# A change to a kernel

A Trainium2 kernel in raw Bass. Each change is traced through the code before it is run; then its result is given, and at the end why.

## The inputs

From the reference program:

~~~python
kernel_name = 'mk_recurrent_d4_jaxref_r8_f1b6e8'
~~~

The reference program's inputs, by name, type and shape:

~~~text
L0_attn_x: float32 [8, 512, 128]
L0_attn_Wq: float32 [128, 128]
L0_attn_Wk: float32 [128, 128]
L0_attn_Wv: float32 [128, 128]
L0_attn_Wbeta: float32 [128, 16]
L0_attn_Wg: float32 [128, 128]
L0_attn_Wout: float32 [128, 128]
L0_attn_ln_g: float32 [128]
L0_attn_ln_b: float32 [128]
L0_ffn_cn_w1: float32 [128, 128]
L0_ffn_cn_b1: float32 [128]
L0_ffn_cn_w2: float32 [128, 64]
L0_ffn_cn_b2: float32 [64]
L0_ffn_cn_w3: float32 [64, 32]
L0_ffn_cn_b3: float32 [32]
L0_ffn_cn_w4: float32 [32, 1]
L0_ffn_cn_b4: float32 [1]
L0_ffn_gc_w1: float32 [128, 64]
L0_ffn_gc_b1: float32 [64]
L0_ffn_gc_w2: float32 [64, 32]
L0_ffn_gc_b2: float32 [32]
L0_ffn_gc_w3: float32 [32, 1]
L0_ffn_gc_b3: float32 [1]
L0_ffn_adaptive_range: float32 [1]
L1_attn_ln_w: float32 [2, 128]
L1_attn_ln_b: float32 [2, 128]
L1_attn_Wk: float32 [2, 128, 128]
L1_attn_Wv: float32 [2, 128, 128]
L1_attn_Wr: float32 [2, 128, 128]
L1_attn_Wo: float32 [2, 128, 128]
L1_ffn_wqkv: float32 [2, 128, 1536]
L1_ffn_q_scale: float32 [2, 64]
L1_ffn_k_scale: float32 [2, 64]
L1_ffn_wo: float32 [2, 512, 128]
L1_ffn_ln_g: float32 [2, 128]
L1_ffn_ln_b: float32 [2, 128]
L1_ffn_w1: float32 [2, 128, 682]
L1_ffn_b1: float32 [2, 682]
L1_ffn_w2: float32 [2, 341, 128]
L1_ffn_b2: float32 [2, 128]
L2_attn_in_proj_w: float32 [512, 128]
L2_attn_conv_w: float32 [256, 1, 4]
L2_attn_conv_b: float32 [256]
L2_attn_x_proj_w: float32 [96, 256]
L2_attn_dt_proj_w: float32 [256, 64]
L2_attn_dt_proj_b: float32 [256]
L2_attn_dt_ln_w: float32 [64]
L2_attn_b_ln_w: float32 [16]
L2_attn_c_ln_w: float32 [16]
L2_attn_A_log: float32 [256, 16]
L2_attn_D: float32 [256]
L2_attn_out_proj_w: float32 [128, 256]
L2_ffn_router_w: float32 [128, 4]
L2_ffn_router_b: float32 [4]
L2_ffn_w1: float32 [4, 128, 512]
L2_ffn_w3: float32 [4, 128, 512]
L2_ffn_w2: float32 [4, 512, 128]
L3_attn_Wqkv: float32 [384, 128]
L3_attn_bqkv: float32 [384]
L3_attn_q_gamma: float32 [8]
L3_attn_q_beta: float32 [8]
L3_attn_k_gamma: float32 [8]
L3_attn_k_beta: float32 [8]
L3_attn_alpha: float32 [16]
L3_attn_Wproj: float32 [128, 128]
L3_attn_bproj: float32 [128]
L3_ffn_cn_w1: float32 [128, 128]
L3_ffn_cn_b1: float32 [128]
L3_ffn_cn_w2: float32 [128, 64]
L3_ffn_cn_b2: float32 [64]
L3_ffn_cn_w3: float32 [64, 32]
L3_ffn_cn_b3: float32 [32]
L3_ffn_cn_w4: float32 [32, 1]
L3_ffn_cn_b4: float32 [1]
L3_ffn_gc_w1: float32 [128, 64]
L3_ffn_gc_b1: float32 [64]
L3_ffn_gc_w2: float32 [64, 32]
L3_ffn_gc_b2: float32 [32]
L3_ffn_gc_w3: float32 [32, 1]
L3_ffn_gc_b3: float32 [1]
L3_ffn_adaptive_range: float32 [1]
~~~

## The kernel

This version passes the check below. Parts that the changes do not touch are left out, as marked.

~~~python
from contextlib import ExitStack
import numpy as np
import concourse.bass as bass
from concourse import mybir
F32 = mybir.dt.float32
BF16 = mybir.dt.bfloat16
ALU = mybir.AluOpType
ACT = mybir.ActivationFunctionType
AX = mybir.AxisListType
B, T, D = 8, 512, 128
NT = T // 128
LN_EPS = 1e-5
NORM_SCALE = 2.0 ** 36
NORM_FLOOR = 2.0 ** -64
BIG = 1e30
H1, DH, WIN, HID = 8, 64, 64, 341
HCH = [(0, 128), (128, 128), (256, HID - 256)]
NS, R = 16, 64
NE, FCH = 4, 4
H3, D3 = 16, 8
TOPK = max(1, int(T * 0.05))
DEPTH = 2
def constants():
# ... lines 24 to 48 left out
    c["tie"] = np.repeat(np.tile(low, (1, NT)), 128, 0)
# ... lines 50 to 69 left out
    dup = lambda a: np.tile(np.concatenate([a, a], 1), (1, 2)).T
# ... lines 71 to 75 left out
def weights(a):
# ... lines 77 to 129 left out
    for n in ("gamma", "beta"):
        row = np.concatenate([np.tile(a[f"L3_attn_{p}_{n}"], H3) for p in "qk"])
# ... lines 132 to 135 left out
    return w
def packed(parts):
    out = np.zeros((128, sum(v.shape[1] for v in parts.values())), np.float32)
    at = 0
    for v in parts.values():
        out[:v.shape[0], at:at + v.shape[1]] = v
        at += v.shape[1]
    return out
class Steps:
    def __init__(self, nc, ctx, layer):
        self.nc, self.ctx, self.layer, self.all = nc, ctx, layer, {}
    def __getitem__(self, name):
        if name not in self.all:
            self.all[name] = self.ctx.enter_context(self.nc.semaphore(f"{self.layer}_{name}"))
        return self.all[name]
    def clear(self):
        engines = (self.nc.sync, self.nc.scalar, self.nc.vector, self.nc.gpsimd, self.nc.tensor)
        for n, s in enumerate(self.all.values()):
            engines[n % 5].sem_clear(s)
        self.nc.all_engine_barrier()
def build(nc, x_in, w_in, c_in, out, wcols, ccols, upto=99, probe=None):
    ctx = ExitStack()
    def sb(name, shape, c=None):
        return (c or ctx).enter_context(nc.sbuf_tensor(name, shape, F32))
    with ctx:
# ... lines 161 to 163 left out
        bank = [ctx.enter_context(nc.psum_tensor(f"bank{i}", [128, 512], F32)) for i in range(8)]
        x = sb("x", [128, T])
        xn = sb("xn", [128, T])
        hold = sb("hold", [128, 6, T])
        wk, u, qn, sg, x0, xn0 = (hold[:, i] for i in range(6))
        rot = sb("rot", [128, DEPTH * 4, T])
        pick = ctx.enter_context(nc.sbuf_tensor("pick", [96, 32], BF16))
# ... lines 171 to 173 left out
        keep = sb("keep", [128, 4, 4])
        def W(name, r=None, lo=0, n=None):
            o, rows, cols = wcols[name]
            return w_sb[0:(r or rows), o + lo:o + lo + (cols - lo if n is None else n)]
        def C(name, r=None):
            o, rows, cols = ccols[name]
            return c_sb[0:(r or rows), o:o + cols]
        def mm(o, lhsT, rhs, start=True, stop=True):
            return nc.tensor.matmul(o, lhsT, rhs, start=start, stop=stop)
        act = nc.scalar.activation
        tt, ts, stt = nc.vector.tensor_tensor, nc.vector.tensor_scalar, nc.vector.scalar_tensor_tensor
        with ExitStack() as c0:
            S = Steps(nc, c0, "setup")
# ... lines 187 to 189 left out
            with nc.Block(no_gpsimd_drain=True) as block:
                @block.sync
                def _(sp):
                    sp.dma_start(w_sb[:], w_in).then_inc(S["loaded"], 16)
                    sp.dma_start(c_sb[:], c_in[:, 0:once]).then_inc(S["loaded"], 16)
                    sp.dma_start(tables[:], c_in[:, once:]).then_inc(S["loaded"], 16)
                @block.tensor
                def _(pe):
                    pe.wait_ge(S["loaded"], 48)
                    for n, (name, part) in enumerate((name, part) for name in ("gamma", "beta") for part in range(2)):
                        r = nc.tensor.transpose(bank[0][:, 128 * n:128 * n + 128],
                                                W(f"l3_{name}", lo=128 * part, n=128), C("ident"))
                    r.then_inc(S["by_channel"], 1)
                @block.scalar
                def _(a):
                    a.wait_ge(S["loaded"], 48)
                    act(pick[:], C("pick"), ACT.Copy)
                    act(a_neg[:], W("l2_alog"), ACT.Exp).then_inc(S["exp_a"], 1)
                    act(alpha[:, 0], W("l3_alpha"), ACT.Sigmoid).then_inc(S["alpha"], 1)
                @block.vector
                def _(v):
# ... lines 211 to 220 left out
                        ts(couple[:, n, 3:4], W(f"{lay}_gc_b3"), 0.5, None, ALU.mult)
                    v.wait_ge(S["exp_a"], 1)
                    ts(a_neg[:], a_neg[:], -1.0, None, ALU.mult)
                    v.wait_ge(S["alpha"], 1)
                    ts(alpha[:, 1], alpha[:, 0], -1.0, 1.0, ALU.mult, ALU.add)
                    heads = [W(name, n=256).rearrange("p (g d) -> p g d", d=D3) for name in ("l3_qkv", "l3_bqkv")]
                    for n, w3 in enumerate(heads):
                        nc.vector.tensor_reduce(head_sum[:, n], w3, AX.X, ALU.add).then_inc(S["head_sum"], 1)
                    v.wait_ge(S["head_sum"], 2)
                    ts(head_sum[:], head_sum[:], 1.0 / D3, None, ALU.mult).then_inc(S["head_mean"], 1)
                    v.wait_ge(S["head_mean"], 1)
                    for n, w3 in enumerate(heads):
                        tt(w3, w3, head_sum[:, n, :, None].to_broadcast([128, 2 * H3, D3]), ALU.subtract)
                    v.wait_ge(S["by_channel"], 1)
                    nc.vector.tensor_copy(by_channel[:], bank[0][:, 0:512:128]).then_inc(S["by_channel_sb"], 1)
                    v.wait_ge(S["by_channel_sb"], 1)
                    for n, kept in enumerate(("quarter", "group32", "quarter", "group32")):
                        ts(keep[:, n], C(kept), by_channel[:, n:n + 1], None, ALU.mult)
            S.clear()
        def keep_clock(b, n):
            for _ in range(n):
                mm(b[:], C("ident"), xn[:])
        class Norm:
            def __init__(self, S, name, src, dst, sq, rs, banks, gain=None, shift=None):
                self.S, self.n, self.src, self.dst, self.sq, self.rs = S, name, src, dst, sq, rs
                self.xc, self.var, self.gain, self.shift = banks[0:2], banks[2:4], gain, shift
                self.halves = [(e, slice(e * T // 2, (e + 1) * T // 2)) for e in range(2)]
            def pe(self, pe):
                for e, half in self.halves:
                    mm(self.xc[e][:, 0:T // 2], C("centre"), self.src[:, half]).then_inc(self.S[self.n + "_xc"], 1)
                for e, half in self.halves:
                    pe.wait_ge(self.S[self.n + "_sq"], e + 1)
                    mm(self.var[e][:, 0:T // 2], C("mean"), self.sq[:, half]).then_inc(self.S[self.n + "_var"], 1)
            def act(self, a):
                for e, half in self.halves:
                    a.wait_ge(self.S[self.n + "_xc"], e + 1)
                    act(self.sq[:, half], self.xc[e][:, 0:T // 2], ACT.Square).then_inc(self.S[self.n + "_sq"], 1)
                for e, half in self.halves:
                    a.wait_ge(self.S[self.n + "_var"], e + 1)
                    act(self.rs[:, half], self.var[e][:, 0:T // 2], ACT.Ln, bias=C("eps5")).then_inc(self.S[self.n + "_ln"], 1)
                    a.wait_ge(self.S[self.n + "_ln"], e + 1)
                    act(self.rs[:, half], self.rs[:, half], ACT.Exp, scale=-0.5).then_inc(self.S[self.n + "_rs"], 1)
            def dve(self, v):
                done = [self.n + "_half", self.n]
                for e, half in self.halves:
# ... lines 266 to 269 left out
                    else:
                        stt(dst, xc, self.gain, rs, ALU.mult, ALU.mult).then_inc(self.S[self.n + "_g"], 1)
                if self.gain is not None:
                    for e, half in self.halves:
                        v.wait_ge(self.S[self.n + "_g"], e + 1)
                        ts(self.dst[:, half], self.dst[:, half], self.shift, None, ALU.add).then_inc(self.S[done[e]], 1)
        class Coupling:
            def __init__(self, S, lay, n, c, banks, src, relieved=False):
                self.relieved = relieved
                self.S, self.lay, self.n, self.b, self.src = S, lay, n, banks, src
                self.o = [sb(f"{lay}_cyc{k}", [128, T], c) for k in range(3)]
                self.h1, self.h2, self.h3, self.th, self.m = (
                    sb(f"{lay}_ff{k}", [128, T], c) for k in range(5))
                self.sm = sb(f"{lay}_ctx", [128, 8], c)
            def pe(self, pe):
# ... lines 285 to 294 left out
                for k in range(3):
                    src = self.src if k == 0 else self.o[k - 1][:]
                    if k:
                        yield
                    pe.wait_ge(S["gc3_tanh"] if k == 0 else S["cycle"], max(k, 1))
                    mm(b[0][:], W(lay + "_cn_w1"), src).then_inc(S["cn1"], 1)
                    mm(b[1][:], C("twist"), src).then_inc(S["twist"], 1)
# ... lines 302 to 345 left out
            def act_silu(self, a):
                a.wait_ge(self.S["cycle"], 3)
                act(self.th[:], self.o[2][:], ACT.Silu).then_inc(self.S["gate"], 1)
            def dve_context(self, v):
                S, sm = self.S, self.sm
                nc.vector.reduce_sum(sm[:, 4:5], self.src, AX.X).then_inc(S["ctx_sum"], 1)
                v.wait_ge(S["ctx_sum"], 1)
                ts(sm[:, 0:1], sm[:, 4:5], 1.0 / T, None, ALU.mult).then_inc(S["ctx"], 1)
            def dve(self, v):
# ... lines 355 to 359 left out
                v.wait_ge(S["base_a"], 1)
                stt(sm[:, 6:7], sm[:, 5:6], couple[:, n, 1:2], couple[:, n, 2:3], ALU.mult, ALU.add).then_inc(S["base_b"], 1)
                v.wait_ge(S["base_b"], 1)
                ts(sm[:, 7:8], sm[:, 6:7], 0.1, None, ALU.add).then_inc(S["base"], 1)
# ... lines 364 to 377 left out
            def gpsimd(self, g, k):
                src = self.src if k == 0 else self.o[k - 1][:]
                g.wait_ge(self.S["cycle_m"], k + 1)
                nc.gpsimd.tensor_tensor(self.o[k][:], src, self.m[:], ALU.add).then_inc(self.S["cycle"], 1)
        def layer1():
            with ExitStack() as c:
                S = Steps(nc, c, "l1")
# ... lines 385 to 397 left out
                KW = WIN + 128
                pe_ = [sb(f"l1_probs{e}", [128, 4, 256], c) for e in range(2)]
                nmax = [sb(f"l1_nmax{e}", [128, 4], c) for e in range(2)]
                NU = 2 * NT
                PW = 104
# ... lines 403 to 409 left out
                with nc.Block(no_gpsimd_drain=True) as block:
                    @block.tensor
                    def _(pe):
# ... lines 413 to 456 left out
                        def turn_outputs(i, q):
                            pe.wait_ge(S["ot"], NU * i + 2 * q + 2)
                            for g in range(4):
                                r = nc.tensor.transpose(bank[4][:, 128 * g:128 * g + 128],
                                                        ot[:, 2 * g:2 * g + 2, :].rearrange("p a d -> p (a d)"), C("ident"))
                            r.then_inc(S["oturn"], 1)
                        lx.pe(pe)
                        def time_mix(i):
                            pe.wait_ge(S["xn"] if i == 0 else S["h"], 1)
                            mm(bank[6][:], C("centre"), h[i][:]).then_inc(S["mix_xc"], 1)
                            yield
# ... lines 468 to 479 left out
                        for i in range(DEPTH):
                            pe.wait_ge(S["hs_a"], i + 1)
                            pe.wait_ge(S["hs_b"], i + 1)
                            def project(n):
                                k = 8 * i + n
                                if n >= 2:
                                    pe.wait_ge(S["t1"], k - 1)
                                    pe.wait_ge(S["t2"], k - 1)
                                mm(bank[n % 2][:], W(f"l1_qkv{i}", lo=128 * n, n=128), hs[:]).then_inc(S["pj"], 1)
                                mm(bank[2 + n % 2][:], W(f"l1_swap{i}", lo=128 * n, n=128), hs[:]).then_inc(S["px"], 1)
                            def norms(n):
                                k = 8 * i + n
                                pe.wait_ge(S["sqq"], k + 1)
                                if n >= 2:
                                    pe.wait_ge(S["rn_ln"], k - 1)
                                mm(bank[4 + n % 2][:], C("head64"), sqq[n % 2][:]).then_inc(S["ss"], 1)
# ... lines 496 to 503 left out
                            for q in range(NT):
# ... lines 505 to 511 left out
                                mm(bank[6 + q % 2][:], hs[:, 128 * q:128 * q + 128],
                                   W(f"l1_qkv{i}", lo=1024)).then_inc(S["vp"], 1)
                            pe.wait_ge(S["ones"], 2)
                            pe.wait_ge(S["rn"], 8 * (i + 1))
# ... lines 516 to 536 left out
                            for n, (o, w) in enumerate(HCH):
                                mm(bank[3 + 2 * n][0:w], W(f"l1_w1_{i}", lo=HID + o, n=w), nrm[:]).then_inc(S["gp"], 1)
                                mm(bank[2 + 2 * n][0:w], W(f"l1_w1_{i}", lo=o, n=w), nrm[:]).then_inc(S["ap"], 1)
                            for n, (o, w) in enumerate(HCH):
                                pe.wait_ge(S["gg"], 3 * i + n + 1)
# ... lines 542 to 544 left out
                    def _(a):
# ... lines 546 to 562 left out
                        for i in range(DEPTH):
# ... lines 564 to 566 left out
                            if i:
                                a.wait_ge(S["x2"], i)
                            a.wait_ge(S["xn"], 1)
                            act(hs[0:64], src[0:64], ACT.Copy).then_inc(S["hs_a"], 1)
                            def root(n):
                                k = 8 * i + n
                                a.wait_ge(S["ss"], k + 1)
                                if k >= 2:
                                    a.wait_ge(S["qk"], k - 1)
                                act(rn[n % 2][:], bank[4 + n % 2][:], ACT.Ln, scale=NORM_SCALE,
                                    bias=C("floor")).then_inc(S["rn_ln"], 1)
                                a.wait_ge(S["rn_ln"], k + 1)
                                act(rn[n % 2][:], rn[n % 2][:], ACT.Exp, scale=-0.5, bias=C("norm_back")).then_inc(S["rn"], 1)
# ... lines 580 to 590 left out
                            def fetch_v(q):
                                a.wait_ge(S["vp"], NT * i + q + 1)
                                act(vt[:, q, 0:H1, 0:DH], bank[6 + q % 2][:].rearrange("p (h d) -> p h d", d=DH),
                                    ACT.Copy).then_inc(S["vt"], 1)
                            fetch_v(0)
                            fetch_v(1)
                            def outputs_back(q):
                                a.wait_ge(S["oturn"], NT * i + q + 1)
                                act(of[:, :, 128 * q:128 * q + 128], bank[4][:].rearrange("p (g t) -> p g t", g=4),
                                    ACT.Copy).then_inc(S["of"], 1)
                            def exponent(u):
                                e, n0 = u % 2, WIN if u >= 2 else 2 * WIN
                                a.wait_ge(S["centred"], NU * i + u + 1)
                                act(pe_[e][:, :, n0:256], pe_[e][:, :, n0:256], ACT.Exp).then_inc(S["exp"], 1)
# ... lines 605 to 630 left out
                        a.wait_ge(S["x2"], DEPTH)
                        act(rs[:], xf[2][:], ACT.Silu).then_inc(S["gate"], 1)
                    @block.vector
                    def _(v):
# ... lines 635 to 640 left out
                        lx.dve(v)
                        v.wait_ge(S["xn"], 1)
                        def time_mix(i):
                            src = h[i][:]
                            yield
                            v.wait_ge(S["mix_rs"], i + 1)
                            stt(nrm[:], bank[6][:], W(f"l1_ln_w{i}"), rs[:], ALU.mult, ALU.mult).then_inc(S["mix_g"], 1)
                            v.wait_ge(S["mix_g"], i + 1)
                            ts(nrm[:], nrm[:], W(f"l1_ln_b{i}"), None, ALU.add).then_inc(S["mix"], 1)
# ... lines 650 to 663 left out
                        for i in range(DEPTH):
                            src = xf[i]
                            nc.vector.tensor_copy(hs[64:128, 1:T], src[64:128, 0:T - 1]).then_inc(S["hs_b"], 1)
                            def turn(n):
                                k = 8 * i + n
                                v.wait_ge(S["rn"], k + 1)
                                v.wait_ge(S["t3"], k + 1)
                                if n == 0 and i:
                                    v.wait_ge(S["score"], 2 * NU * i)
                                stt(qk[:, n * T:(n + 1) * T], rn[n % 2][:], 1e12, t1[n % 2][:], ALU.min,
                                    ALU.mult).then_inc(S["qk"], 1)
                            mix = time_mix(i)
                            for n in range(8):
# ... lines 677 to 680 left out
                                if k >= 2:
                                    v.wait_ge(S["qk"], k - 1)
                                tt(t1[n % 2][:], bank[n % 2][:], rot[:, table], ALU.mult).then_inc(S["t1"], 1)
                                v.wait_ge(S["px"], k + 1)
                                if k >= 2:
                                    v.wait_ge(S["t3"], k - 1)
                                tt(t2[n % 2][:], bank[2 + n % 2][:], rot[:, table + 1], ALU.mult).then_inc(S["t2"], 1)
                                if n:
                                    turn(n - 1)
                                next(mix, None)
                            turn(7)
                            def centre(u):
# ... lines 693 to 703 left out
                                v.wait_ge(S["scored"], 2 * k + 2)
                                nc.vector.tensor_reduce(nmax[e][:], pe_[e][:, :, WIN + n0:256], AX.X, ALU.max).then_inc(S["max"], 1)
                                v.wait_ge(S["max"], k + 1)
                                tt(pe_[e][:, :, WIN + n0:256], pe_[e][:, :, WIN + n0:256],
                                   nmax[e][:, :, None].to_broadcast([128, 4, KW - n0]), ALU.subtract).then_inc(S["centred"], 1)
                            def outputs(u):
                                q, e = u // 2, u % 2
                                k = NU * i + u
                                v.wait_ge(S["pv"], 2 * k + 2)
                                o = bank[6 + e][:, 0:260].rearrange("p (h d) -> p h d", d=65)
                                nc.vector.reciprocal(oinv[:, 4 * e:4 * e + 4, None], o[:, :, 64:65]).then_inc(S["oinv"], 1)
                                v.wait_ge(S["oinv"], k + 1)
                                if k >= 2:
                                    v.wait_ge(S["oturn"], NT * i + q)
                                tt(ot[:, e:H1:2], o[:, :, 0:64],
                                   oinv[:, 4 * e:4 * e + 4, None].to_broadcast([128, 4, 64]), ALU.mult).then_inc(S["ot"], 1)
# ... lines 720 to 737 left out
                            v.wait_ge(S["ffn_out"], i + 1)
                            stt(xf[i + 1][:], bank[0][:], W(f"l1_b2_{i}"), x1[:], ALU.add, ALU.add).then_inc(S["x2"], 1)
                            v.wait_ge(S["x2"], i + 1)
                        v.wait_ge(S["gate"], 1)
                        v.wait_ge(S["h"], DEPTH)
                        tt(m[:], rs[:], h[2][:], ALU.mult).then_inc(S["m"], 1)
# ... lines 744 to 746 left out
                    def _(g):
                        for k in range(8 * DEPTH):
                            g.wait_ge(S["t1"], k + 1)
                            g.wait_ge(S["t2"], k + 1)
                            nc.gpsimd.tensor_tensor(t1[k % 2][:], t1[k % 2][:], t2[k % 2][:], ALU.add).then_inc(S["t3"], 1)
                S.clear()
        def layer2():
            with ExitStack() as c:
                S = Steps(nc, c, "l2")
# ... lines 756 to 764 left out
                parts, mid = (c.enter_context(nc.sbuf_tensor("l2_" + n, [96, T], BF16)) for n in ("parts", "mid"))
# ... lines 766 to 773 left out
                with nc.Block(no_gpsimd_drain=True) as block:
                    @block.tensor
                    def _(pe):
                        lx.pe(pe)
                        pe.wait_ge(S["xn"], 1)
                        for n in range(4):
                            mm(bank[n][:], W("l2_in", lo=128 * n, n=128), xn[:]).then_inc(S["in"], 1)
                        for q in range(NT):
                            mm(bank[4][:, NE * q:NE * q + NE], xn[:, 128 * q:128 * q + 128], W("l2_router"), True, False)
# ... lines 783 to 787 left out
                            r = mm(bank[5][0:96], W("l2_xproj", lo=96 * n, n=96), u[:, n], n == 0, n == 1)
                        r.then_inc(S["xproj"], 1)
                        keep_clock(bank[7], 1)
                        pe.wait_ge(S["xsq"], 1)
                        mm(bank[6][0:96], C("rms"), xr[0:96]).then_inc(S["xms"], 1)
                        keep_clock(bank[7], 2)
                        pe.wait_ge(S["xd"], 1)
                        for n in range(2):
                            mm(bank[n][:], W("l2_dt", lo=128 * n, n=128), xd[0:64]).then_inc(S["dtp"], 1)
                        mm(bank[6][0:96], C("three"), xd[0:96]).then_inc(S["three"], 1)
                        pe.wait_ge(S["gates"], 1)
                        pe.wait_ge(S["sg"], 2)
                        pe.wait_ge(S["dtz"], 2)
                        def gather(n):
                            pe.wait_ge(S["hc"], n + 1)
                            mm(bank[6][:], C("ident"), hc[n % 2][:, 0], n == 0, n == NS - 1).then_inc(S["y"], 1)
                        def down(n):
                            pe.wait_ge(S["hg"], n + 1)
                            mm(bank[0][:], W(f"l2_w2_{n // FCH}", lo=128 * (n % FCH), n=128), hg[n % 2][:], n == 0,
                               n == NE * FCH - 1).then_inc(S["down"], 1)
                        assert NS == NE * FCH
                        pe.wait_ge(S["parts"], 3)
                        for n in range(NS):
                            e, k = n // FCH, n % FCH
                            if k == 0:
                                if e:
                                    pe.wait_ge(S["xg"], e)
                                for q in range(NT):
                                    r = mm(bank[1][:, 128 * q:128 * q + 128], gt[:, q, e:e + 1].to_broadcast([128, 128]),
                                           C("ident"))
                                r.then_inc(S["gbc"], 1)
                            if n:
                                pe.wait_ge(S["db"], n)
                            mm(bank[2][:], pick[:, n:n + 1].to_broadcast([96, 128]), parts[:]).then_inc(S["Bn"], 1)
                            if n:
                                pe.wait_ge(S["cn"], n)
                            mm(bank[3][:], pick[:, NS + n:NS + n + 1].to_broadcast([96, 128]), parts[:]).then_inc(S["Cn"], 1)
                            if n >= 2:
                                pe.wait_ge(S["silu"], n - 1)
                            mm(bank[4 + 3 * (n % 2)][:], W(f"l2_w1_{e}", lo=128 * k, n=128), xn[:]).then_inc(S["w1"], 1)
                            if n >= 2:
                                gather(n - 2)
                            if n:
                                pe.wait_ge(S["hg"], n)
                            if k == 0:
                                pe.wait_ge(S["xg"], e + 1)
                            mm(bank[5][:], W(f"l2_w3_{e}", lo=128 * k, n=128), xg[e % 2]).then_inc(S["w3"], 1)
                            if n:
                                down(n - 1)
                        gather(NS - 2)
                        gather(NS - 1)
                        down(NS - 1)
                        pe.wait_ge(S["yg"], 2)
                        for n in range(2):
                            r = mm(bank[2][:], W("l2_out", lo=128 * n, n=128), cv[:, n], n == 0, n == 1)
                        r.then_inc(S["s"], 1)
                    @block.scalar
                    def _(a):
                        nc.scalar.preload_act_table_set("natural_log_exp_and_others")
                        lx.act(a)
                        for n in range(2):
# ... lines 849 to 853 left out
                        for n in range(2):
                            a.wait_ge(S["conv"], n + 1)
                            act(u[:, n], cv[:, n], ACT.Silu).then_inc(S["u"], 1)
                        nc.scalar.preload_act_table_set("natural_log_exp_and_others")
                        a.wait_ge(S["centred"], 1)
# ... lines 859 to 865 left out
                        for n in range(2):
                            a.wait_ge(S["dtp"], n + 1)
                            act(cv[:, n], bank[n][:], ACT.Abs, bias=W("l2_dt_b", lo=n, n=1)).then_inc(S["dt_abs"], 1)
                        for n in range(2):
                            a.wait_ge(S["dt_abs"], n + 1)
                            act(cv[:, n], cv[:, n], ACT.Exp, scale=-1.0).then_inc(S["dt_exp"], 1)
                        a.wait_ge(S["three"], 1)
                        act(parts[:], bank[6][0:96], ACT.Copy).then_inc(S["parts"], 1)
                        a.wait_ge(S["dt_exp"], 1)
                        act(cv[:, 0], cv[:, 0], ACT.Ln, bias=C("one")).then_inc(S["dt_ln"], 1)
                        a.wait_ge(S["left"], 1)
                        act(mid[:], left[0:96], ACT.Copy).then_inc(S["mid"], 1)
                        a.wait_ge(S["dt_exp"], 2)
                        act(cv[:, 1], cv[:, 1], ACT.Ln, bias=C("one")).then_inc(S["dt_ln"], 1)
                        a.wait_ge(S["mid"], 1)
                        act(parts[32:64], mid[32:64], ACT.Copy).then_inc(S["parts"], 1)
                        nc.scalar.preload_act_table_set("exp_and_others")
                        def expert(n):
                            a.wait_ge(S["w1"], n + 1)
                            if n >= 2:
                                a.wait_ge(S["hg"], n - 1)
                            act(h1[n % 2][:], bank[4 + 3 * (n % 2)][:], ACT.Tanh, scale=0.5).then_inc(S["h1"], 1)
                        a.wait_ge(S["dt"], 2)
                        for n in range(NS):
                            if n:
# ... lines 891 to 900 left out
                        expert(NS - 1)
                        a.wait_ge(S["down"], NE * FCH)
                        act(rs[:], bank[0][:], ACT.Silu).then_inc(S["gate"], 1)
                    @block.vector
                    def _(v):
# ... lines 906 to 919 left out
                        l4 = bank[4][:, 0:NT * NE].rearrange("p (q e) -> p q e", e=NE)
                        nc.vector.tensor_reduce(nm[:], l4, AX.X, ALU.max).then_inc(S["lmax"], 1)
                        v.wait_ge(S["lmax"], 1)
                        tt(lg[:], l4, nm[:, :, None].to_broadcast([128, NT, NE]), ALU.subtract).then_inc(S["centred"], 1)
# ... lines 924 to 933 left out
                        v.wait_ge(S["gt"], 2)
                        v.wait_ge(S["ge"], 2)
                        tt(g3[:], g3[:], g4[:], ALU.add).then_inc(S["gt"], 1)
                        v.wait_ge(S["gt"], 3)
                        nc.vector.tensor_reduce(lg[:], g3[:], AX.X, ALU.add).then_inc(S["rank"], 1)
                        v.wait_ge(S["rank"], 1)
                        stt(gt[:], lg[:], 2.0, pw[:], ALU.is_lt, ALU.mult).then_inc(S["kept"], 1)
                        v.wait_ge(S["kept"], 1)
                        nc.vector.tensor_reduce(nm[:], gt[:], AX.X, ALU.add).then_inc(S["gsum"], 1)
                        v.wait_ge(S["gsum"], 1)
                        nc.vector.reciprocal(nm[:], nm[:]).then_inc(S["ginv"], 1)
                        v.wait_ge(S["ginv"], 1)
                        stt(gt[:], gt[:], 0.5, nm[:, :, None].to_broadcast([128, NT, NE]), ALU.mult,
                            ALU.mult).then_inc(S["gates"], 1)
                        v.wait_ge(S["xrs"], 1)
                        stt(xd[0:96], bank[5][0:96], W("l2_xln"), rs[0:96], ALU.mult, ALU.mult).then_inc(S["xd"], 1)
                        for n in range(2):
                            v.wait_ge(S["dt_abs"], n + 1)
                            ts(dt[:, n], bank[n][:], W("l2_dt_b", lo=n, n=1), None, ALU.add).then_inc(S["dtz"], 1)
                        v.wait_ge(S["parts"], 1)
                        tt(left[0:96], bank[6][0:96], parts[:], ALU.subtract).then_inc(S["left"], 1)
                        v.wait_ge(S["mid"], 1)
                        v.wait_ge(S["left"], 1)
                        tt(parts[64:96], left[64:96], mid[64:96], ALU.subtract).then_inc(S["parts"], 1)
                        for n in range(2):
                            v.wait_ge(S["dt_ln"], n + 1)
                            stt(dt[:, n], dt[:, n], 0.0, cv[:, n], ALU.max, ALU.add).then_inc(S["dt"], 1)
                        for n in range(2):
                            v.wait_ge(S["dt"], n + 1)
                            tt(du[:, n], dt[:, n], u[:, n], ALU.mult).then_inc(S["du"], 1)
                        v.wait_ge(S["du"], 2)
                        def scan(n):
                            for k in range(2):
                                v.wait_ge(S["da"], 2 * n + k + 1)
                                v.wait_ge(S["db"], n + 1)
                                if n >= 2:
                                    v.wait_ge(S["hc"], n - 1)
                                nc.vector.tensor_tensor_scan(hh[n % 2][:, k], da[n % 2][:, k], db[n % 2][:, k], 0.0,
                                                             ALU.mult, ALU.add).then_inc(S["h"], 1)
                        def expert(n):
                            v.wait_ge(S["h1"], n + 1)
                            stt(h1[n % 2][:], h1[n % 2][:], 1.0, bank[4 + 3 * (n % 2)][:], ALU.add, ALU.mult).then_inc(S["silu"], 1)
                            v.wait_ge(S["silu"], n + 1)
                            v.wait_ge(S["w3"], n + 1)
                            if n >= 2:
                                v.wait_ge(S["down"], n - 1)
                            tt(hg[n % 2][:], h1[n % 2][:], bank[5][:], ALU.mult).then_inc(S["hg"], 1)
                        for n in range(NS):
                            e = n // FCH
                            if n:
                                expert(n - 1)
                            v.wait_ge(S["Bn"], n + 1)
                            if n >= 2:
                                v.wait_ge(S["h"], 2 * n - 2)
                            tt(db[n % 2][:], du[:], bank[2][:, None, :].to_broadcast([128, 2, T]),
                               ALU.mult).then_inc(S["db"], 1)
                            if n % FCH == 0:
                                v.wait_ge(S["gbc"], e + 1)
                                if e >= 2:
                                    v.wait_ge(S["w3"], FCH * (e - 1))
                                tt(xg[e % 2], xn[:], bank[1][:], ALU.mult).then_inc(S["xg"], 1)
                            if n:
                                scan(n - 1)
                        expert(NS - 1)
                        scan(NS - 1)
                        v.wait_ge(S["y"], NS)
                        v.wait_ge(S["y1"], NS - 1)
                        for n, yn in enumerate((bank[6], y1)):
                            stt(du[:, n], u[:, n], W("l2_D", lo=n, n=1), yn[:], ALU.mult, ALU.add).then_inc(S["yd"], 1)
                        v.wait_ge(S["w3"], NE * FCH)
                        for n in range(2):
                            v.wait_ge(S["yd"], n + 1)
                            tt(cv[:, n], du[:, n], sg[:, n], ALU.mult).then_inc(S["yg"], 1)
                        v.wait_ge(S["s"], 1)
                        v.wait_ge(S["gate"], 1)
                        tt(sq[:], rs[:], bank[2][:], ALU.mult).then_inc(S["m"], 1)
                        v.wait_ge(S["m"], 1)
                        tt(x[:], x[:], sq[:], ALU.add).then_inc(S["x_new"], 1)
                    @block.gpsimd
                    def _(g):
                        for n in range(NS):
                            g.wait_ge(S["h"], 2 * n + 2)
# ... lines 1016 to 1029 left out
        def layer3():
            with ExitStack() as c:
                S = Steps(nc, c, "l3")
                t = lambda n, f=T: sb("l3_" + n, [128, f], c)
                RS, RM = 6, 4
# ... lines 1035 to 1038 left out
                G = 2 * H3
# ... lines 1040 to 1042 left out
                VW = 11
# ... lines 1044 to 1060 left out
                SC = D3 ** -0.5
                g8 = "p q (g d) -> p (q g) d"
                GH = NT * H3
                tiles = [(q, h) for q in range(NT) for h in range(H3)]
                N = len(tiles)
                FIRST = 7
                op = Opening(S, [cp.h1, cp.h2, cp.h3, cp.m, cp.o[0], cp.o[1], cp.h1, cp.h2], bank[0], bank[1], bank[2],
                             bank[6], bank[7])
                OPEN = 26
# ... lines 1070 to 1072 left out
                with nc.Block(no_gpsimd_drain=True) as block:
                    @block.sync
                    def _(sp):
                        sp.dma_start(x0, x_in[b + 1]).then_inc(S["x0"], 16)
                    @block.tensor
                    def _(pe):
                        lx.pe(pe)
                        pe.wait_ge(S["xn"], 1)
                        for q in range(NT):
                            mm(bank[q][:, 0:384], xn[:, 128 * q:128 * q + 128], W("l3_qkv")).then_inc(S["qkv"], 1)
                        keep_clock(bank[6], 2)
                        for n, part in enumerate((1, 0)):
# ... lines 1085 to 1089 left out
                        def linear_kv():
                            pe.wait_ge(S["soft"], 1)
                            pe.wait_ge(S["ones"], 1)
                            for q in range(NT):
                                r = mm(bank[6][:, 0:H3 * 9], qk2[:, 1, q], vt[:, q, 0:H3].rearrange("p h d -> p (h d)"),
                                       q == 0, q == NT - 1)
                            r.then_inc(S["kv"], 1)
                            for q in range(NT):
                                r = nc.tensor.transpose(bank[7][:, 128 * q:128 * q + 128], qk2[:, 0, q], C("ident"))
                            r.then_inc(S["qf_turn"], 1)
                        def linear_out():
                            pe.wait_ge(S["kvm"], 1)
                            pe.wait_ge(S["qft"], 1)
                            for q in range(NT):
                                r = mm(bank[6 + q // 2][:, 256 * (q % 2):256 * (q % 2) + H3 * 9],
                                       qft[:, 128 * q:128 * q + 128], kvm[:].rearrange("p h d -> p (h d)"))
                            r.then_inc(S["lin"], 1)
                        def score(n):
                            q, h = tiles[n]
                            if n >= 3:
                                pe.wait_ge(S["sc"], n - 2)
                            if q == 0:
                                pe.wait_ge(S["qm"], min(h, 3) + 1)
                                pe.wait_ge(S["km"], h // 4 + 1)
                            mm(bank[n % 3][:], qm[:, h % 4, 128 * q:128 * q + 128],
                               km[:, h // 4, :]).then_inc(S["score"], 1)
                        def values(n):
                            q, h = tiles[n]
                            pe.wait_ge(S["pt"], n + 1)
                            if h == 0 and q:
                                pe.wait_ge(S["og"], q)
                            for k in range(NT):
                                r = mm(bank[5][:, 9 * h:9 * (h + VW)], pt[n % 2][:, 128 * k:128 * k + 128],
                                       vt[:, k, h:h + VW].rearrange("p h d -> p (h d)"),
                                       k == 0, k == NT - 1)
                            r.then_inc(S["pv"], 1)
                        pe.wait_ge(S["vt"], NT)
                        pe.wait_ge(S["zeros"], 1)
                        LEAD = 5
# ... lines 1129 to 1172 left out
                            r = nc.tensor.transpose(bank[3][:, 128 * q:128 * q + 128], oo[:, q], C("ident"))
# ... lines 1174 to 1178 left out
                        def turn_out(a, n):
                            a.wait_ge(S["turned"], n + 1)
                            if n >= 2:
                                a.wait_ge(S["pv"], n - 1)
                            act(pt[n % 2][:], bank[3 + n % 2][:], ACT.Copy).then_inc(S["pt"], 1)
# ... lines 1184 to 1194 left out
                        def mask_q(r):
                            act(qm[:, r], bank[4][:], ACT.Identity, scale=keep[:, 0, r:r + 1],
                                bias=keep[:, 2, r:r + 1]).then_inc(S["qm"], 1)
                        def mask_k(g):
                            act(km[:, g], bank[5][:], ACT.Identity, scale=keep[:, 1, g:g + 1],
                                bias=keep[:, 3, g:g + 1]).then_inc(S["km"], 1)
# ... lines 1201 to 1204 left out
                        def fetch(n):
                            a.wait_ge(S["score"], n + 1)
                            if n >= RS:
                                a.wait_ge(S["kept"], n - RS + 1)
                            act(sc[n % RS][:], bank[n % 3][:], ACT.Copy).then_inc(S["sc"], 1)
                        def exponent(n):
                            q, h = tiles[n]
                            a.wait_ge(S["nmx"], n + 1)
                            if n >= RM:
                                a.wait_ge(S["pp"], n - RM + 1)
                            act(ex[n % RM][:], sc[n % RS][:], ACT.Exp, scale=SC, bias=nmx[n % RM][:],
                                accum_out=zs[:, q, h:h + 1]).then_inc(S["ex"], 1)
                        def take_outputs(q):
                            a.wait_ge(S["pv"], H3 * (q + 1))
                            if q >= 2:
                                a.wait_ge(S["os"], q - 1)
                            act(og[q % 2][:], bank[5][:, 0:H3 * 9].rearrange("p (h d) -> p h d", d=9),
                                ACT.Copy).then_inc(S["og"], 1)
# ... lines 1223 to 1271 left out
                    def _(v):
                        def outputs(v, q):
                            v.wait_ge(S["og"], q + 1)
                            v.wait_ge(S["ex"], H3 * (q + 1))
                            o9 = og[q % 2][:]
                            stt(den[:, 0, :, None], zs[:, q, :, None], 1e-8, o9[:, :, D3:9], ALU.mult, ALU.add).then_inc(S["den"], 1)
                            v.wait_ge(S["den"], 3 * q + 1)
                            nc.vector.reciprocal(den[:, 1], den[:, 0]).then_inc(S["den"], 1)
# ... lines 1280 to 1286 left out
                        lx.dve(v)
                        v.wait_ge(S["xn"], 1)
                        cp.dve_context(v)
                        def square_sums(q):
                            v.wait_ge(S["qk_sq"], q + 1)
                            nc.vector.tensor_reduce(mu[:].rearrange("p (a q g) -> p a q g", a=2, q=NT)[:, :, q],
                                                    qk2[:, :, q].rearrange("p a (g d) -> p a g d", d=D3), AX.X,
                                                    ALU.add).then_inc(S["qk_ss"], 1)
# ... lines 1295 to 1301 left out
                        for q in range(NT):
                            tt(vt[:, q, 0:H3, 0:D3], bank[q][:, 256:384].rearrange("p (h d) -> p h d", d=D3),
                               W("l3_bqkv", lo=256).rearrange("p (h d) -> p h d", d=D3), ALU.add).then_inc(S["vt"], 1)
                        q3 = qk[:].rearrange("p a q (g d) -> p (a q g) d", d=D3)
                        s3 = qk2[:].rearrange("p a q (g d) -> p (a q g) d", d=D3)
# ... lines 1307 to 1321 left out
                        def soft_centre():
                            nc.vector.tensor_reduce(mx[:], s3, AX.X, ALU.max).then_inc(S["soft_m"], 1)
                            v.wait_ge(S["soft_m"], 1)
                            tt(s3, s3, wide(mx), ALU.subtract).then_inc(S["soft_c"], 1)
                        def soft_divide():
                            v.wait_ge(S["soft_e"], 1)
                            nc.vector.tensor_reduce(mu[:], s3, AX.X, ALU.add).then_inc(S["soft_s"], 1)
                            v.wait_ge(S["soft_s"], 1)
                            nc.vector.reciprocal(mu[:], mu[:]).then_inc(S["soft_r"], 1)
                            v.wait_ge(S["soft_r"], 1)
                            tt(s3, s3, wide(mu), ALU.mult).then_inc(S["soft"], 1)
                        def mask_kv():
                            v.wait_ge(S["kv"], 1)
                            tt(kvm[:], bank[6][:, 0:H3 * 9].rearrange("p (h d) -> p h d", d=9),
                               C("headcol")[:, :, None].to_broadcast([128, H3, 9]), ALU.mult).then_inc(S["kvm"], 1)
# ... lines 1337 to 1355 left out
                        for p in range(N // 2):
                            pair = (2 * p, 2 * p + 1)
                            for n in pair:
                                v.wait_ge(S["sc"], n + 1)
                                if n >= RM:
                                    v.wait_ge(S["nmx"], n - RM + 1)
                                    v.wait_ge(S["kept"], n - RM + 1)
                                nc.vector.max(m8[n % RM][:, 0], sc[n % RS][:]).then_inc(S["top"], 1)
                            for k in range(TOPK // 8):
                                for n in pair:
# ... lines 1366 to 1369 left out
                                for n in pair:
                                    v.wait_ge(S["rest"], rests(n, k))
                                    nc.vector.max(m8[n % RM][:, k + 1], wk_[n % 2][:]).then_inc(S["top"], 1)
                            if p > 2 and (2 * p - 4) % H3 == 0:
                                outputs(v, (2 * p - 4) // H3 - 1)
# ... lines 1375 to 1404 left out
                        def smallest_exponent(n):
                            g.wait_ge(S["top"], tops(n, 0))
                            if n >= RM:
                                g.wait_ge(S["ex"], n - RM + 1)
                            nc.gpsimd.tensor_scalar(nmx[n % RM][:], m8[n % RM][:, 0, 0:1], -SC, None, ALU.mult).then_inc(S["nmx"], 1)
# ... lines 1410 to 1427 left out
        class Opening:
            def __init__(self, S, tiles, kb, qb, sums, b2, b3):
                self.S, self.kb, self.qb, self.sums, self.b2, self.b3 = S, kb, qb, sums, b2, b3
                self.sq, self.rs, self.ksq, self.qsq, self.rk, self.rq, self.kn, self.beta = tiles
            def pe(self, pe):
                S = self.S
# ... lines 1434 to 1453 left out
            def act(self, a):
                S = self.S
# ... lines 1456 to 1482 left out
            def dve(self, v):
                S = self.S
# ... lines 1485 to 1501 left out
        with ExitStack() as c0:
            S = Steps(nc, c0, "first")
# ... lines 1504 to 1506 left out
                def _(sp):
                    sp.dma_start(x0, x_in[0]).then_inc(S["x0"], 16)
                @block.tensor
                def _(pe):
                    for _ in op.pe(pe):
                        pass
                @block.scalar
                def _(a):
                    for _ in op.act(a):
                        pass
                @block.vector
                def _(v):
                    for _ in op.dve(v):
                        pass
            S.clear()
        with nc.Fori(0, B) as b:
            with ExitStack() as c:
                S = Steps(nc, c, "l0")
# ... lines 1525 to 1538 left out
                    def _(sp):
                        sp.dma_start(out[b], x[:]).then_inc(S["out"], 16)
                        sp.wait_ge(S["out"], 16)
                    @block.tensor
                    def _(pe):
                        def gather(i):
                            pe.wait_ge(S["sq8"], i + 1)
                            mm(bank[6][:], C(f"reduce{i}"), sq8[i % 2][:], i == 0, i == 7).then_inc(S["gathered"], 1)
# ... lines 1547 to 1588 left out
                        def scan(i):
                            v.wait_ge(S["dec"], i + 1)
                            v.wait_ge(S["src"], i + 1)
                            if i >= 2:
                                v.wait_ge(S["sq8"], i - 1)
                            nc.vector.tensor_tensor_scan(st[i % 2][:], dec[i % 2][:], src[i % 2][:], 0.0,
                                                         ALU.mult, ALU.add).then_inc(S["st"], 1)
# ... lines 1596 to 1623 left out
                    def _(g):
                        for i in range(8):
                            g.wait_ge(S["st"], i + 1)
                            if i >= 2:
                                g.wait_ge(S["gathered"], i - 1)
                            nc.gpsimd.tensor_tensor(sq8[i % 2][:], st[i % 2][:], qn, ALU.mult).then_inc(S["sq8"], 1)
# ... lines 1630 to 1636 left out
        with ExitStack() as c:
            S = Steps(nc, c, "store")
            with nc.Block(no_gpsimd_drain=True) as block:
                @block.sync
                def _(sp):
                    sp.dma_start(out[B], x[:]).then_inc(S["out"], 16)
                    sp.wait_ge(S["out"], 16)
def by_channels(x):
    return np.ascontiguousarray(np.concatenate([x, x[:1]]).transpose(0, 2, 1))
def columns(parts):
    at, found = 0, {}
    for k, v in parts.items():
        found[k] = (at, v.shape[0], v.shape[1])
        at += v.shape[1]
    return found
def kernel(**inputs):
# ... lines 1653 to 1659 left out
    args = [nc.dram_tensor(n + "_dram", v.shape, F32, kind="ExternalInput").ap() for n, v in arrays.items()]
    out = nc.dram_tensor("out_dram", (B + 1, D, T), F32, kind="ExternalOutput").ap()
# ... lines 1662 to 1665 left out
~~~

## The check

Each version is built for the chip and then run in the instruction-level simulator with its race detector on. The run must end, and the outputs must be finite and agree with the reference within bounds. A version can fail by a data race, a semaphore race, a deadlock, NaN or inf, wrong values, a read of memory that it has not written, or a refusal by the build. The simulator fills memory that was never written with NaN and refuses most reads of bytes that still belong to an earlier tile.

## Change 1, to the kernel above

~~~diff
--- before.py
+++ after.py
@@ -239,7 +239,7 @@
             S.clear()
         def keep_clock(b, n):
             for _ in range(n):
-                mm(b[:], C("ident"), xn[:])
+                mm(b[:], C("ident"), rot[:, 0])
         class Norm:
             def __init__(self, S, name, src, dst, sq, rs, banks, gain=None, shift=None):
                 self.S, self.n, self.src, self.dst, self.sq, self.rs = S, name, src, dst, sq, rs
@@ -806,7 +806,11 @@
                             mm(bank[0][:], W(f"l2_w2_{n // FCH}", lo=128 * (n % FCH), n=128), hg[n % 2][:], n == 0,
                                n == NE * FCH - 1).then_inc(S["down"], 1)
                         assert NS == NE * FCH
-                        pe.wait_ge(S["parts"], 3)
+                        def w1(n):
+                            e, k = n // FCH, n % FCH
+                            if n >= 2:
+                                pe.wait_ge(S["silu"], n - 1)
+                            mm(bank[4 + 3 * (n % 2)][:], W(f"l2_w1_{e}", lo=128 * k, n=128), xn[:]).then_inc(S["w1"], 1)
                         for n in range(NS):
                             e, k = n // FCH, n % FCH
                             if k == 0:
@@ -816,15 +820,17 @@
                                     r = mm(bank[1][:, 128 * q:128 * q + 128], gt[:, q, e:e + 1].to_broadcast([128, 128]),
                                            C("ident"))
                                 r.then_inc(S["gbc"], 1)
+                            if n == 0:
+                                w1(0)
+                                pe.wait_ge(S["parts"], 3)
                             if n:
                                 pe.wait_ge(S["db"], n)
                             mm(bank[2][:], pick[:, n:n + 1].to_broadcast([96, 128]), parts[:]).then_inc(S["Bn"], 1)
                             if n:
                                 pe.wait_ge(S["cn"], n)
                             mm(bank[3][:], pick[:, NS + n:NS + n + 1].to_broadcast([96, 128]), parts[:]).then_inc(S["Cn"], 1)
-                            if n >= 2:
-                                pe.wait_ge(S["silu"], n - 1)
-                            mm(bank[4 + 3 * (n % 2)][:], W(f"l2_w1_{e}", lo=128 * k, n=128), xn[:]).then_inc(S["w1"], 1)
+                            if n:
+                                w1(n)
                             if n >= 2:
                                 gather(n - 2)
                             if n:
@@ -952,12 +958,23 @@
                             ts(dt[:, n], bank[n][:], W("l2_dt_b", lo=n, n=1), None, ALU.add).then_inc(S["dtz"], 1)
                         v.wait_ge(S["parts"], 1)
                         tt(left[0:96], bank[6][0:96], parts[:], ALU.subtract).then_inc(S["left"], 1)
+                        def step_size(n):
+                            v.wait_ge(S["dtz"], n + 1)
+                            v.wait_ge(S["dt_ln"], n + 1)
+                            stt(dt[:, n], dt[:, n], 0.0, cv[:, n], ALU.max, ALU.add).then_inc(S["dt"], 1)
+                        def gate(e):
+                            v.wait_ge(S["gbc"], e + 1)
+                            if e == 0:
+                                v.wait_ge(S["dt"], 1)
+                            if e >= 2:
+                                v.wait_ge(S["w3"], FCH * (e - 1))
+                            tt(xg[e % 2], xn[:], bank[1][:], ALU.mult).then_inc(S["xg"], 1)
+                        step_size(0)
                         v.wait_ge(S["mid"], 1)
                         v.wait_ge(S["left"], 1)
                         tt(parts[64:96], left[64:96], mid[64:96], ALU.subtract).then_inc(S["parts"], 1)
-                        for n in range(2):
-                            v.wait_ge(S["dt_ln"], n + 1)
-                            stt(dt[:, n], dt[:, n], 0.0, cv[:, n], ALU.max, ALU.add).then_inc(S["dt"], 1)
+                        gate(0)
+                        step_size(1)
                         for n in range(2):
                             v.wait_ge(S["dt"], n + 1)
                             tt(du[:, n], dt[:, n], u[:, n], ALU.mult).then_inc(S["du"], 1)
@@ -987,11 +1004,8 @@
                                 v.wait_ge(S["h"], 2 * n - 2)
                             tt(db[n % 2][:], du[:], bank[2][:, None, :].to_broadcast([128, 2, T]),
                                ALU.mult).then_inc(S["db"], 1)
-                            if n % FCH == 0:
-                                v.wait_ge(S["gbc"], e + 1)
-                                if e >= 2:
-                                    v.wait_ge(S["w3"], FCH * (e - 1))
-                                tt(xg[e % 2], xn[:], bank[1][:], ALU.mult).then_inc(S["xg"], 1)
+                            if n and n % FCH == 0:
+                                gate(e)
                             if n:
                                 scan(n - 1)
                         expert(NS - 1)
~~~

### Trace

1. The hunks in order.
   - `keep_clock`: the moving operand changes from `xn[:]` to `rot[:, 0]`.
   - Layer 2 PE: the wait `parts` >= 3 leaves the place before the loop, and a helper `w1(n)` appears (wait `silu`, bank 4 or 7, increment `w1`).
   - PE loop: at n = 0, `w1(0)` and then `parts` >= 3 follow the `gbc` group. At n > 0, `w1(n)` keeps its old place.
   - DVE: `step_size(n)` (`dtz`, `dt_ln`, `dt`, `cv`) and `gate(e)` (`gbc`, `dt`, `w3`, `xg`, bank 1) are defined. The order becomes step 0, third slice of `parts`, gate 0, step 1.
   - DVE loop: the gate runs only for n = 4, 8, 12.

2. Is `rot[:, 0]` written and legal? `rot` is `[128, DEPTH * 4, T]` F32, so `rot[:, 0]` is `[128, 512]` in SBUF. The output is 512 fp32, one whole bank, as before. Layer 1 multiplies `rot[:, table]` and `rot[:, table + 1]` with whole 128-partition banks, so the content is a resident table. The allocation is outside the batch loop, and setup ends in `S.clear()` with an all-engine barrier. The line that ties `tables` to `rot` is left out. No printed line writes `rot` after setup. Dropping the `xn` read removes an access and no wait.

3. What does `w1(0)` overwrite now that it can run before `parts` reaches 3? It writes bank 4, which held the router logits. The printed readers are `tensor_reduce(nm[:], l4...)` and `tt(lg[:], l4, ...)`, which increment `lmax` and `centred`. The chain of DVE waits runs from there through `rank`, `kept`, `gsum` and `ginv` to `gates`. PE holds `pe.wait_ge(S["gates"], 1)` before the loop. The `rank` chain uses `g3`, whose producers are partly unprinted, but ACT waits on `centred` and the router weights come from it. Bank 4 is free by then.

4. Does the `gbc` group lose protection in bank 1? It needs the ACT `Abs` read and the DVE `ts` read of `bank[1]` finished. DVE waits `dt_abs` >= 2 before the second `ts`, which raises `dtz` to 2, and PE waits `dtz` >= 2. Both readers are covered without `parts`. `gt` is complete by `gates`.
   The first `Bn` product at n = 0 still stands behind `parts` >= 3, the two ACT increments and one DVE increment. `Cn` follows on the same queue, and every later reader of `parts` is behind that wait too. `gather(0)` into bank 6 comes at n = 2, later still.

5. PE by hand.
   - n = 0: `gbc` = 1, `w1` = 1 in bank 4, wait `parts` 3, `Bn` = 1, `Cn` = 1, wait `xg` 1, `w3` = 1.
   - n = 1: `w1(1)` goes to bank 7 with no `silu` wait; only PE clock products wrote there, and matmuls complete in order.
   - n = 4: wait `xg` >= 1, `gbc` = 2, then `w1(4)` waits `silu` >= 3, as before.
   - n = 15: `w1(15)` waits `silu` >= 14 and makes `w1` = 16.
   Each n issues exactly one `w1`.

6. Is there a circular wait around the new DVE order? DVE issues `left`, then step 0 waits `dtz` >= 1 and `dt_ln` >= 1. ACT reaches the first `Ln` after `three`, its `parts` copy and `dt_exp` >= 1; `left` is needed only afterwards. ACT then does `mid` on `left` = 1, which was already issued. DVE takes `mid` and writes `parts[64:96]`.
   Gate 0 waits `gbc` >= 1. PE raises it on `gates`, `sg` >= 2 and `dtz` >= 2, before its own `parts` wait. Leaving `parts` >= 3 in front would not have formed a cycle either, as DVE's share precedes gate 0. Step 1 waits `dt_ln` = 2, which ACT gives after `dt_exp` >= 2. Then `dt` = 2 releases ACT's `a.wait_ge(S["dt"], 2)`.
   The producer of `sg` is left out; a producer behind `dt` = 2 would close a cycle. It uses banks that `Bn` and `Cn` overwrite, and no printed ACT line between `dtp` and the loop makes it, so an early place fits.

7. What memory does gate 0 write early? The allocation of `xg` is left out. `v.wait_ge(S["w3"], NE * FCH)` before the late writes of `cv[:, n]` suggests that `xg` shares `cv`. Taking `xg[0]` as `cv[:, 0]`: its last ACT write is the first `Ln` and its last read is step 0, which raises `dt` to 1. Gate 0 has `v.wait_ge(S["dt"], 1)`, and only step 0 can give that first increment. ACT's second `Ln` may overlap gate 0, but touches `cv[:, 1]`, which step 1 reads later. Gate 1 at n = 4 would take `cv[:, 1]`; by then `dt` >= 2 has been waited on. The half assignment is consistent with the new wait, though not printed.

8. Does step 0 read `dt[:, 0]` safely before the `mid` wait that used to imply completion? DRAIN does not make a same-engine read-after-write safe, per the Trainium skill's Vector page, so a wait is needed. `v.wait_ge(S["dtz"], n + 1)` supplies it. The `dt_ln` wait covers `cv[:, n]` from ACT. Step 1 has both at 2. The `du` products keep their `dt` waits.

9. Do the removed DVE waits matter? The old gate at n = 0 waited only on `gbc` >= 1, kept in `gate`. For e = 1 it is `gbc` 2; for e = 2, `gbc` 3 and `w3` 4; for e = 3, `gbc` 4 and `w3` 8: unchanged. `xg` still counts 1 to 4. PE refills bank 1 at n = 4 only after `xg` >= 1, so gate 0's bank read does not meet that write. During gate 0, PE can be in banks 4, 2, 3, not 1.

10. ACT's `expert(0)` could once rely on `w1` >= 1 meaning `parts` = 3. It stands after `dt` >= 2, whose second increment follows DVE's slice of `parts`, and after ACT's own slice on its FIFO queue. It writes `h1[0]` and reads bank 4, covered by `w1` = 1. Since `db[0]` is behind `Bn` 1, that write keeps its old order.

11. Weighing: no printed line shows a fault. The riskiest new access is gate 0's early write of `xg[0]`, possibly over `cv[:, 0]`; `v.wait_ge(S["dt"], 1)` closes it. The residual doubt is in the unprinted allocations and the `sg` producer. The forecast is that the version passes.

Verdict before the run: it passes the check (chance of passing: 88 in 100).

### Result

The version passed the check.

## Why change 1 passed

A near version failed with a data race:

~~~text
RaceCondition: Single-core race (core 0)
READ(l2_dt) without proper synchronization with prior op WRITE(l2_dt) which is DVE instruction #294, but this READ is only synchronized with DVE instructions through #293.
Prior Instruction I-2825 : DVE TensorScalarPtr wait:S[l2_dt_abs]>=1 out=[dt.float32@l2_dt_set:[[1024, 128], [1, 512]]] in=[dt.float32@bank0_set:[[512, 128], [1, 512]], dt.float32@weights_set+13712:[[22028, 128], [1, 1]]] op0=AluOpType.add reverse0=False op1=AluOpType.bypass reverse1=False apply_transpose=False is_tensor_scalar_addr=False is_scalar_tensor_tensor=False is_tensor_tensor_scan=False negate_second_output=False  update:S[l2_dtz]++1
[cut]
~~~

From that version to this one:

~~~diff
--- before.py
+++ after.py
@@ -240,5 +240,5 @@
         def keep_clock(b, n):
             for _ in range(n):
-                mm(b[:], C("ident"), xn[:])
+                mm(b[:], C("ident"), rot[:, 0])
         class Norm:
             def __init__(self, S, name, src, dst, sq, rs, banks, gain=None, shift=None):
@@ -960,4 +960,5 @@
                         tt(left[0:96], bank[6][0:96], parts[:], ALU.subtract).then_inc(S["left"], 1)
                         def step_size(n):
+                            v.wait_ge(S["dtz"], n + 1)
                             v.wait_ge(S["dt_ln"], n + 1)
                             stt(dt[:, n], dt[:, n], 0.0, cv[:, n], ALU.max, ALU.add).then_inc(S["dt"], 1)
~~~

The place that could most easily break is the read of `dt[:, 0]` in `step_size(0)`. It now comes directly after the `left` subtraction on the DVE queue. In the kernel before the change, `v.wait_ge(S["left"], 1)` preceded that read. `left` is issued after both `ts(dt[:, n], ...)` writes, so its completion covered them. The wait on `mid`, which ACT produces after `left`, implied the same.

The near version moved the step ahead of those waits and had only `dt_ln` inside it. The message names the `ts` that waits for `dt_abs` >= 1 and increments `dtz`, DVE #294. The read was ordered only through #293. The reader is not printed, but is likely the `stt` of `step_size(0)`. `dt_ln` orders ACT's work after `dt_abs`, not after DVE's own write. `v.wait_ge(S["dtz"], n + 1)` adds that order.

The rule comes from the message: a same-engine read needs a wait or an explicit drain reaching its writer. The Trainium skill's Vector page agrees that DRAIN is no such order, but it also measured that one intervening DVE op removes the stale read. Here the second `ts` and `left` intervene, so on that point checker and page differ. Harm on a chip is not run.

Early gate 0 is held by `gbc` >= 1 and `dt` >= 1.

The trace in hindsight. Step 8 decided it: it asked what covered `dt[:, 0]` once the `mid` wait came later, and closed it with the `dtz` wait, which the near version's message confirms. The recount agrees: one `w1` per n, 16 in all; `silu` 3 at n = 4 and 14 at n = 15; `w3` 4 and 8 for e = 2 and 3; `parts` 3 from two ACT and one DVE increments.

Steps 2, 3, 6 and 7 rested partly on left-out lines: the load of `rot`, the producers of `g3`, the producer of `sg`, and whether `xg` shares `cv`. The pass settles for the checker that none of these causes a race, deadlock or wrong value. It does not show the layout of `xg`.

To carry over. When an instruction is moved ahead of waits on its own Vector queue, list what those waits implied about earlier writes of the same engine. A wait on another engine's result, such as `dt_ln`, need not cover them.
